# A change to a kernel

A Trainium2 kernel in raw Bass. Each change is traced through the code before it is run; then its result is given, and at the end why.

## The inputs

From the reference program:

~~~python
kernel_name = 'mk_macaron_d2_jaxref_r4_6ea76e'
~~~

The reference program's inputs, by name, type and shape:

~~~text
L0_attn_x: float32 [8, 1024, 256]
L0_attn_w_qkv: float32 [256, 768]
L0_attn_w_out: float32 [256, 256]
L0_attn_b_out: float32 [256]
L0_ffn_Wr: float32 [256, 8]
L0_ffn_br: float32 [8]
L0_ffn_W_up: float32 [4, 256, 682]
L0_ffn_b_up: float32 [4, 682]
L0_ffn_W_down: float32 [8, 682, 256]
L0_ffn_b_down: float32 [8, 256]
L1_attn_ln_gamma: float32 [256]
L1_attn_ln_beta: float32 [256]
L1_attn_in_proj_w: float32 [1024, 256]
L1_attn_conv_w: float32 [512, 1, 4]
L1_attn_conv_b: float32 [512]
L1_attn_x_proj_w: float32 [96, 512]
L1_attn_dt_proj_w: float32 [512, 64]
L1_attn_dt_proj_b: float32 [512]
L1_attn_A_log: float32 [512, 16]
L1_attn_D: float32 [512]
L1_attn_out_proj_w: float32 [256, 512]
L1_ffn_W_r: float32 [256, 256]
L1_ffn_W_k: float32 [256, 256]
L1_ffn_W_v: float32 [256, 256]
L1_ffn_mu_r: float32 [256]
L1_ffn_mu_k: float32 [256]
~~~

## The kernel

This version passes the check below. Parts that the changes do not touch are left out, as marked.

~~~python
import concourse.bass as bass
from concourse import mybir
from contextlib import ExitStack
fp32 = mybir.dt.float32
bf16 = mybir.dt.bfloat16
i32 = mybir.dt.int32
ACT = mybir.ActivationFunctionType
ALU = mybir.AluOpType
AX = mybir.AxisListType
P = 128
B, L, D = 8, 1024, 256
N_TOK = B * L
LT = L // P
DH = D // P
TILES = N_TOK // P
BANK = 512
# ... lines 17 to 23 left out
def hold(eng, sem, value, passed):
    eng.wait_ge(sem, value)
    eng.sem_inc(passed, 1)
class Link:
    def __init__(self, eng, sem):
        self.eng, self.sem, self.base, self.n = eng, sem, 0, 0
    def at(self, base):
        self.base, self.n = base, 0
# ... lines 32 to 37 left out
    def step(self, ins):
        self.inc(ins)
        self.wait()
class Pool_:
# ... lines 42 to 48 left out
    def sb(self, name, shape, dt=fp32):
        return self.ctx.enter_context(self.nc.sbuf_tensor(f"{self.stage}_{name}", shape, dt))
    def ps(self, name, shape, dt=fp32):
        return self.ctx.enter_context(self.nc.psum_tensor(f"{self.stage}_{name}", shape, dt))
    def sem(self, name):
        self.all_sems.append(self.nc.alloc_semaphore(f"{self.stage}_{name}"))
        return self.all_sems[-1]
    def sems(self, name, n=2):
        return [self.sem(f"{name}{u}") for u in range(n)]
# ... lines 58 to 64 left out
        ins = dve.bn_aggr(mv[:, t, :], stats[:, t, :])
# ... lines 66 to 71 left out
        ins = dve.tensor_scalar(xn[:, t, :], x[:, t, :], mv[:, t, 0:1], rstd[:, t:t + 1],
                                ALU.subtract, ALU.mult)
# ... lines 74 to 90 left out
def moe_router(nc, tag, x_in, x_out, xn_dram, Wr, br, consts, logit):
    with ExitStack() as ctx:
# ... lines 93 to 106 left out
        consts_loaded = a.sem("consts_loaded")
# ... lines 108 to 112 left out
        d_step, g_step, passed = a.sem("d_step"), a.sem("g_step"), a.sem("passed")
# ... lines 114 to 185 left out
def moe_choose(nc, tag, xn_dram, st_dram, consts, logit, slots):
    with ExitStack() as ctx:
# ... lines 188 to 193 left out
        mx = a.sb("mx", [P, TILES])
        den = a.sb("den", [P, TILES])
        rden = a.sb("rden", [P, TILES])
        S = a.sb("S", [P, E, TILES])
# ... lines 198 to 223 left out
        consts_loaded = a.sem("consts_loaded")
# ... lines 225 to 230 left out
        d_step = a.sem("d_step")
# ... lines 232 to 342 left out
def moe_ffn(nc, tag, x_out, xn_dram, Wup, bup, Wdown, bdown, consts, slots):
    HALF, HT = 512, 4
    IT = 2 * GS
    with ExitStack() as ctx:
# ... lines 347 to 361 left out
        ident_loaded, bu_loaded, ones_ready = a.sem("ident_loaded"), a.sem("bu_loaded"), a.sem("ones_ready")
# ... lines 363 to 368 left out
        gate_ready, bu_ready, passed = a.sem("gate_ready"), a.sem("bu_ready"), a.sem("passed")
        with nc.Block() as block:
# ... lines 371 to 384 left out
            def _(pool):
# ... lines 386 to 403 left out
                def add(n, m):
# ... lines 405 to 526 left out
NH, HD = 16, 16
GH = 4
GROUPS = B * NH // GH
HG = NH // GH
AUG = 2 * HD
PARTS = 3
QREP = (3, 2, 1)
SK = 6 * HD
def qkv(nc, tag, x_in, qs, ks, vs, Wqkv, consts):
    with ExitStack() as ctx:
# ... lines 537 to 549 left out
        va = [a.sb(f"va{u}", [P, HG, LT, GH, AUG]) for u in range(2)]
# ... lines 551 to 553 left out
        consts_loaded = a.sem("consts_loaded")
# ... lines 555 to 560 left out
        d_step, g_step, passed = a.sem("d_step"), a.sem("g_step"), a.sem("passed")
        QP = 2 * DH * 2
        with nc.Block() as block:
            @block.sync
            def _(sp):
                sp.dma_start(ident[:, :], consts["ident"]).then_inc(consts_loaded, 16)
                sp.dma_start(w[:, :, :], Wqkv.rearrange("(h p) e -> p h e", p=P)).then_inc(consts_loaded, 16)
                with sp.Fori(0, B // 2) as i:
                    for u in range(2):
                        sp.wait_ge(xn_ready, 2 * i)
                        sp.dma_start(xt[u][:, :, :], rows(x_in, 2 * i + u)).then_inc(x_loaded[u], 16)
                        for c in range(QP):
                            n = (2 * i + u) * QP + c
                            sp.wait_ge(part3, n + 1)
                            src = (qs, ks)[c // 4].rearrange("b k (h p) t -> b h k p t", p=P)
                            for k in range(PARTS):
                                dst = src[2 * i + u][(c // 2) % 2][k]
# ... lines 578 to 587 left out
            def _(act):
                with act.Fori(0, B // 2) as i:
                    for u in range(2):
# ... lines 591 to 596 left out
                        for c in range(QP):
# ... lines 598 to 600 left out
                            act.copy(part[c % 4][0][:, :], psQ[c % 4][:, :]).then_inc(part1, 1)
                            if c:
                                act.wait_ge(rest1, n)
                                act.copy(part[(c - 1) % 4][1][:, :], rest[(c - 1) % 4][:, :]).then_inc(part2, 1)
                        act.wait_ge(rest1, (b + 1) * QP)
                        act.copy(part[3][1][:, :], rest[3][:, :]).then_inc(part2, 1)
            @block.gpsimd
            def _(pool):
# ... lines 609 to 612 left out
                with pool.Fori(0, B // 2) as i:
                    for u in range(2):
# ... lines 615 to 618 left out
                        for c in range(QP):
                            pool.wait_ge(part2, b * QP + c + 1)
                            pool.tensor_tensor(part[c % 4][2][:, :], rest[c % 4][:, :], part[c % 4][1][:, :],
                                               ALU.subtract).then_inc(part3, 1)
            @block.tensor
            def _(pe):
                pe.wait_ge(consts_loaded, 32)
                with pe.Fori(0, B // 2) as i:
# ... lines 627 to 648 left out
            def _(dve):
                link = Link(dve, d_step)
                dve.wait_ge(g_step, 3)
                with dve.Fori(0, B // 2) as i:
                    for u in range(2):
# ... lines 654 to 656 left out
                        norm_stats(dve, link, xt[u], stats[u], mv[u], stats_ready, passed)
# ... lines 658 to 661 left out
                        for c in range(QP):
                            dve.wait_ge(part1, b * QP + c + 1)
                            dve.wait_ge(part3, b * QP + max(c - 3, 0))
                            dve.tensor_tensor(rest[c % 4][:, :], psQ[c % 4][:, :], part[c % 4][0][:, :],
                                              ALU.subtract).then_inc(rest1, 1)
                        dve.wait_ge(v_stored[u], 16 * i)
                        for c in range(LT // 2):
                            dve.wait_ge(v_ready, 4 * b + c + 1)
                            for g in range(HG):
                                ins = dve.tensor_copy(
# ... lines 672 to 743 stand in the diff
                            for dst, src, which in ((qst, qs, p), (kst, ks, r)):
                                v = src[:, which, heads, :].rearrange("b (x d) t -> b d x t", d=HD)[b]
# ... lines 746 to 925 stand in the diff
        w = a.sb("w", [P, DH, D])
        bb = a.sb("bb", [P, D])
        xt = [a.sb(f"xt{u}", [P, LT, D]) for u in range(2)]
        o = [a.sb(f"o{u}", [P, DH, L]) for u in range(2)]
        y = [a.sb(f"y{u}", [P, LT, D]) for u in range(2)]
        ps = [a.ps(f"ps{k}", [P, 2, D]) for k in range(4)]
        consts_loaded = a.sem("consts_loaded")
        x_loaded, o_loaded, y_stored = a.sems("x_loaded"), a.sems("o_loaded"), a.sems("y_stored")
        ps_ready, xb_ready, y_ready = a.sem("ps_ready"), a.sem("xb_ready"), a.sem("y_ready")
        with nc.Block() as block:
            @block.sync
            def _(sp):
                sp.dma_start(w[:, :, :], Wout.rearrange("(h p) e -> p h e", p=P)).then_inc(consts_loaded, 16)
                sp.dma_start(bb[:, :], bout.rearrange("(o e) -> o e", o=1).to_broadcast([P, D])).then_inc(consts_loaded, 16)
                with sp.Fori(0, B // 2) as i:
                    for u in range(2):
                        sp.wait_ge(y_ready, 4 * 2 * i)
                        sp.dma_start(xt[u][:, :, :], rows(x_in, 2 * i + u)).then_inc(x_loaded[u], 16)
                        sp.dma_start(o[u][:, :, :], oT.rearrange("b (h p) t -> b p h t", p=P)[2 * i + u]).then_inc(o_loaded[u], 16)
            @block.scalar
            def _(act):
                with act.Fori(0, B // 2) as i:
# ... lines 948 to 953 left out
            def _(pool):
                pool.wait_ge(consts_loaded, 32)
                with pool.Fori(0, B // 2) as i:
                    for u in range(2):
                        pool.wait_ge(x_loaded[u], 16 * i + 16)
                        pool.wait_ge(y_stored[u], 16 * i)
                        pool.tensor_tensor(y[u][:, :, :], xt[u][:, :, :],
                                           bb[:, :].rearrange("p (o d) -> p o d", o=1).to_broadcast([P, LT, D]),
                                           ALU.add).then_inc(xb_ready, 1)
            @block.tensor
            def _(pe):
                pe.wait_ge(consts_loaded, 32)
                with pe.Fori(0, B // 2) as i:
# ... lines 967 to 977 left out
            def _(dve):
                with dve.Fori(0, B // 2) as i:
                    for u in range(2):
                        dve.wait_ge(xb_ready, 2 * i + u + 1)
                        for k in range(LT // 2):
                            dve.wait_ge(ps_ready, 4 * (2 * i + u) + k + 1)
                            dve.tensor_tensor(y[u][:, 2 * k:2 * k + 2, :], y[u][:, 2 * k:2 * k + 2, :], ps[k][:, :, :],
                                              ALU.add).then_inc(y_ready, 1)
def channel_mix(nc, tag, x_in, x_out, WrT, WkT, WvT, mu, consts):
    with ExitStack() as ctx:
# ... lines 988 to 1000 left out
        before = a.sb("before", [P, 2, DH, L])
# ... lines 1002 to 1011 left out
        consts_loaded = a.sem("consts_loaded")
# ... lines 1013 to 1017 left out
        r_ready, sg_ready, v_ready, y_ready = a.sem("r_ready"), a.sem("sg_ready"), a.sem("v_ready"), a.sem("y_ready")
        xo_ready = a.sem("xo_ready")
        d_step, g_step, passed = a.sem("d_step"), a.sem("g_step"), a.sem("passed")
# ... lines 1021 to 1048 left out
                def step(b, u, i, last):
                    if not last:
                        rstds(b + 1)
                    pool.wait_ge(v_ready, 4 * b)
                    for c in range(4):
                        pool.wait_ge(kr_ready, 4 * b + c + 1)
                        pool.tensor_tensor(ka[:, c // 2, (c % 2) * BANK:(c % 2 + 1) * BANK], kr[c][:, :], kr[c][:, :],
                                           ALU.mult).then_inc(ka_ready, 1)
                    pool.wait_ge(xo_stored[u], 16 * i)
                    for c in range(4):
                        pool.wait_ge(y_ready, 4 * b + c + 1)
                        pool.tensor_tensor(xo[u][:, c, :], y[:, c, :],
                                           xt[u][:, 2 * c:2 * c + 2, :].rearrange("p t d -> p (t d)"),
                                           ALU.add).then_inc(xo_ready, 1)
# ... lines 1063 to 1080 left out
                def step(b, u, i, last):
                    for c in range(4):
                        act.wait_ge(k_ready, 4 * b + c + 1)
                        act.wait_ge(ka_ready, 4 * b)
                        act.activation(kr[c][:, :], psK[c % 2][:, :], ACT.Relu).then_inc(kr_ready, 1)
                    for c in range(4):
                        act.wait_ge(r_ready, 4 * b + c + 1)
                        act.wait_ge(y_ready, 4 * b)
                        act.activation(sg[:, c, :], psR[c % 2][:, :], ACT.Sigmoid).then_inc(sg_ready, 1)
                    if not last:
                        turned(b + 1)
                    act.wait_ge(xo_ready, 4 * b + 4)
                    act.dma_start(rows(x_out, b), xo[u][:, :, :].rearrange("p c (j d) -> p (c j) d", d=D)).then_inc(xo_stored[u], 16)
# ... lines 1094 to 1117 left out
                def step(b, u, i, last):
                    if not last:
                        normed(b + 1, 1 - u, i + u)
                        mixed(b + 1, 1 - u)
                    dve.wait_ge(xo_ready, 4 * b)
                    for c in range(4):
                        dve.wait_ge(v_ready, 4 * b + c + 1)
                        dve.wait_ge(sg_ready, 4 * b + c + 1)
                        dve.scalar_tensor_tensor(y[:, c, :], psV[c % 2][:, :], 0.5, sg[:, c, :],
                                                 ALU.mult, ALU.mult).then_inc(y_ready, 1)
# ... lines 1128 to 1174 left out
def mamba_inputs(nc, tag, x_in, x_res, stk, brep, crep, ucd, zsd, w, consts):
    with ExitStack() as ctx:
# ... lines 1177 to 1185 left out
        at = 2 * DH
# ... lines 1187 to 1215 left out
        ps = [a.ps(f"ps{k}", [P, L]) for k in range(3)]
        sems = {n: a.sem(n) for n in (
# ... lines 1218 to 1221 left out
        S = sems
# ... lines 1223 to 1284 left out
                def step(b):
                    for j in range(IT_):
                        n = IT_ * b + j
                        pool.wait_ge(S["ln_ready"], n + 1)
                        pool.wait_ge(S["pos_ready"], n + 1)
                        pool.wait_ge(S["rest1"], 2 * n)
                        pool.tensor_tensor(dl[0][:, :], pos[:, :], ln[:, :], ALU.add).then_inc(S["dl_ready"], 1)
                        pool.wait_ge(S["dl_ready"], n + 1)
                        pool.tensor_tensor(dl[1][:, :], dl[0][:, :], uc[:, j, :], ALU.mult).then_inc(S["du_ready"], 1)
                        for q in range(2):
                            pool.wait_ge(S["part2"], 2 * n + q + 1)
                            pool.tensor_tensor(part[q][2][:, :], rest[q][:, :], part[q][1][:, :],
                                               ALU.subtract).then_inc(S["part3"], 1)
# ... lines 1298 to 1376 left out
                def step(b):
                    for j in range(IT_):
                        u = j % 2
                        dve.wait_ge(S["c0_ready"], IT_ * b + j + 1)
                        link.at(TAP0 + (TAPS - 2) * (IT_ * b + j))
                        for k in range(1, TAPS):
                            ins = dve.scalar_tensor_tensor(cv[u][:, :], ub[u][:, k:k + L], tap(j, k), cv[u][:, :],
                                                           ALU.mult, ALU.add)
                            if k < TAPS - 1:
                                ins.then_inc(S["c_step"], 1)
                                dve.wait_ge(S["c_step"], (TAPS - 2) * (IT_ * b + j) + k)
                        ins.then_inc(S["cv_ready"], 1)
# ... lines 1389 to 1462 left out
def mamba_scan(nc, tag, stk, brep, crep, yd, w_alog, consts):
    with ExitStack() as ctx:
# ... lines 1465 to 1482 left out
        consts_loaded, aneg_ready = a.sem("consts_loaded"), a.sem("aneg_ready")
# ... lines 1484 to 1486 left out
        y_ready, ys_ready, passed = a.sem("y_ready"), a.sem("ys_ready"), a.sem("passed")
# ... lines 1488 to 1521 left out
                def step(m, b, u, i, jj, v):
                    act.copy(acur[v][:, :], aneg[:, bass.ds((2 * jj + v) * SG, SG)]).then_inc(acur_ready, 1)
                    act.wait_ge(acur_ready, m + 1)
                    for r in range(SG):
                        n = SG * m + r
                        act.wait_ge(d_ready, n + 1)
                        act.wait_ge(hs_ready, scans_before(b, jj, v, r))
                        act.activation(dA[r % 2][:, :], psD[:, :], ACT.Exp, scale=acur[v][:, r:r + 1]).then_inc(dA_ready, 1)
                    out(m, v, jj, b)
# ... lines 1531 to 1572 left out
                def step(m, b, u, i, jj, v):
                    dve.wait_ge(bc_loaded[u], 32 * i + 32)
                    for r in range(SG):
                        n = SG * m + r
                        dve.wait_ge(u_ready, n + 1)
                        dve.tensor_tensor(dB[r % 2][:, :], psU[r % 2][:, :], br[u][:, :], ALU.mult).then_inc(dB_ready, 1)
                        dve.wait_ge(dB_ready, n + 1)
                        dve.wait_ge(dA_ready, n + 1)
                        k = SG * v + r
                        dve.wait_ge(hc_ready, SG * (NSTK * b + 2 * jj) + max(k - 3, 0))
                        dve.tensor_tensor_scan(hs[r][:, :], dA[r % 2][:, :], dB[r % 2][:, :], 0.0, ALU.mult,
                                               ALU.add).then_inc(hs_ready, 1)
# ... lines 1585 to 1587 left out
                def step(m, b, u, i, jj, v):
                    pool.wait_ge(y_ready, NSTK * b + 2 * jj)
                    for r in range(SG):
                        pool.wait_ge(hs_ready, SG * m + r + 1)
                        pool.tensor_tensor(hc[SG * v + r][:, :], hs[r][:, :], cr[u][:, :], ALU.mult).then_inc(hc_ready, 1)
                stacks(pool, step)
def mamba_output(nc, tag, x_res, x_out, yd, ucd, zsd, w_outT, d_vec):
    with ExitStack() as ctx:
# ... lines 1596 to 1602 left out
        ps = [a.ps(f"ps{k}", [P, 2, D]) for k in range(4)]
        consts_loaded = a.sem("consts_loaded")
        in_loaded, x_loaded, x_stored = a.sems("in_loaded"), a.sems("x_loaded"), a.sems("x_stored")
        skip_ready, gated_ready, ps_ready, x_ready = (a.sem(n) for n in ("skip_ready", "gated_ready", "ps_ready", "x_ready"))
        passed = a.sem("passed")
        with nc.Block() as block:
            @block.sync
            def _(sp):
                sp.dma_start(w[:, :, :], w_outT.rearrange("(h p) e -> p h e", p=P)).then_inc(consts_loaded, 16)
                sp.dma_start(dv[:, :], d_vec).then_inc(consts_loaded, 16)
                def load(b, u):
                    for dst, src in ((y, yd), (uc, ucd), (zs, zsd)):
                        sp.dma_start(dst[u][:, :, :], src.rearrange("b (j p) t -> b p j t", p=P)[b]).then_inc(in_loaded[u], 16)
                    sp.dma_start(xt[u][:, :, :], rows(x_res, b)).then_inc(x_loaded[u], 16)
# ... lines 1617 to 1631 left out
            def _(pool):
                with pool.Fori(0, B // 2) as i:
                    for u in range(2):
                        for j in range(IT_):
                            pool.wait_ge(skip_ready, IT_ * (2 * i + u) + j + 1)
                            pool.tensor_tensor(y[u][:, j, :], y[u][:, j, :], zs[u][:, j, :], ALU.mult).then_inc(gated_ready, 1)
            @block.tensor
            def _(pe):
                pe.wait_ge(consts_loaded, 32)
                with pe.Fori(0, B // 2) as i:
# ... lines 1642 to 1653 left out
            def _(dve):
                dve.wait_ge(consts_loaded, 32)
                def skips(b, i, u):
                    dve.wait_ge(in_loaded[u], 48 * i + 48)
                    for j in range(IT_):
                        dve.scalar_tensor_tensor(y[u][:, j, :], uc[u][:, j, :], dv[:, j:j + 1], y[u][:, j, :],
                                                 ALU.mult, ALU.add).then_inc(skip_ready, 1)
                def sums(b, i, u):
                    dve.wait_ge(x_loaded[u], 16 * i + 16)
                    for k in range(LT // 2):
                        dve.wait_ge(ps_ready, 4 * b + k + 1)
                        dve.tensor_tensor(xt[u][:, 2 * k:2 * k + 2, :], xt[u][:, 2 * k:2 * k + 2, :], ps[k][:, :, :],
                                          ALU.add).then_inc(x_ready, 1)
                skips(0, 0, 0)
                with dve.Fori(0, B // 2 - 1) as i:
                    for u in range(2):
                        skips(2 * i + u + 1, i + u, 1 - u)
                        sums(2 * i + u, i, u)
                skips(B - 1, B // 2 - 1, 1)
                sums(B - 2, B // 2 - 1, 0)
                sums(B - 1, B // 2 - 1, 1)
def constants():
    import numpy as np
    p, r = np.arange(P), np.arange(XR)
    same = (p[:, None] // 16 == p[None, :] // 16)
    col = np.arange(512)
    s, c = col // (E * 16), col % 16
    return {
        "ident": np.eye(P, dtype=np.float32),
# ... lines 1683 to 1691 stand in the diff
        "gather_d": (p[:, None] // NS == p[None, :GD]).astype(np.float32),
        "pcol": p[:, None].astype(np.float32),
        "trow": np.broadcast_to((4 * c + s).astype(np.dtype("bfloat16")), (P, 512)).copy(),
    }
def laid_out(inputs):
    import numpy as np
    w = {k: np.asarray(v) for k, v in inputs.items()}
    out = {}
    out["x"] = w["L0_attn_x"].reshape(N_TOK, D)
    for n in ("Wr", "br", "W_up", "W_down", "b_down"):
        out[n] = w["L0_ffn_" + n]
    bu = np.zeros((NG, FT * P), np.float32)
# ... lines 1704 to 1708 left out
    out["mu"] = np.stack([w["L1_ffn_mu_r"].reshape(DH, P), w["L1_ffn_mu_k"].reshape(DH, P)]).transpose(2, 0, 1).reshape(P, 2 * DH)
# ... lines 1710 to 1712 left out
    w_dt = np.zeros((XR, DI), np.float32)
# ... lines 1714 to 1718 left out
    out["vec"] = np.concatenate([tiles(m["ln_gamma"]), tiles(m["ln_beta"]), taps, tiles(m["conv_b"]), tiles(m["dt_proj_b"])], 1)
    out["d_vec"] = tiles(m["D"])
    out["alog"] = m["A_log"].reshape(NGRP, P).T
    return {k: np.ascontiguousarray(v) for k, v in out.items()}
def build(nc, x, out, w, c):
    def dram(name, shape, dt=fp32):
        return nc.dram_tensor(name, shape, dt).ap()
    x1, x2, x3, x4, x5, res = (dram(n, [N_TOK, D]) for n in ("x1", "x2", "x3", "x4", "x5", "res"))
    table = dram("table", [N_TOK, ROW])
    scores = dram("scores", [P, 512])
# ... lines 1729 to 1734 stand in the diff
    experts = [w[n] for n in ("Wr", "br", "W_up", "b_up", "W_down", "b_down")]
# ... lines 1736 to 1742 stand in the diff
    mamba_inputs(nc, "s1", x4, res, stk, brep, crep, ucd, zsd, w, c)
    mamba_scan(nc, "s2", stk, brep, crep, yd, w["alog"], c)
    mamba_output(nc, "s3", res, x5, yd, ucd, zsd, w["w_mout"], w["d_vec"])
    channel_mix(nc, "c2", x5, out, *mixing, c)
def kernel(**inputs):
    import numpy as np
    import concourse.bacc as bacc
    from concourse.bass_utils import run_bass_kernel_spmd
    nc = bacc.Bacc("TRN2", target_bir_lowering=False, num_devices=1)
    arrays = {}
    def given(name, a):
        arrays[name] = np.ascontiguousarray(a)
        return nc.dram_tensor(name, a.shape, mybir.dt.from_np(a.dtype), kind="ExternalInput").ap()
# ... lines 1756 to 1761 left out
~~~

## The check

Each version is built for the chip and then run in the instruction-level simulator with its race detector on. The run must end, and the outputs must be finite and agree with the reference within bounds. A version can fail by a data race, a semaphore race, a deadlock, NaN or inf, wrong values, a read of memory that it has not written, or a refusal by the build. The simulator fills memory that was never written with NaN and refuses most reads of bytes that still belong to an earlier tile. The race detector takes semaphore waits and drains, with what follows from them, as order. Queue order serves between TensorE's matmuls and transposes, except in the row-tile case below; on another engine it does not order a compute instruction's write after an earlier compute instruction's read, whatever the distance. It also counts as data races, when nothing orders them, two engines on one PSUM bank and 32-partition quadrant, reads included; two matmuls from different row tiles of one tiling mode into one bank and quadrant; and two Pool instructions in which different Q7 cores both read or both write the same 16 partitions, the cores being counted from each operand's start partition. A wait on an engine's compute instruction covers its earlier compute instructions. Most reads of SBUF or PSUM bytes last written under another tensor's name are refused, padding included.

## Change 1, to the kernel above

~~~diff
--- before.py
+++ after.py
@@ -672,72 +672,80 @@
                                     va[u][:, g, 2 * c:2 * c + 2, :, 0:HD],
                                     psV[c % 2][:, :].rearrange("p (j g h d) -> p g j h d", j=2, g=HG, d=HD)[:, g])
                             ins.then_inc(v_copied, 1)
-def attention(nc, tag, qs, ks, vs, oT, consts):
+def attention(nc, tag, qs, ks, vs, oT, rdd, consts):
     with ExitStack() as ctx:
         a = Pool_(nc, ctx, tag)
         identb = a.sb("identb", [P, P], bf16)
-        later_k = a.sb("later_k", [P, P], bf16)
-        later_q = a.sb("later_q", [P, P], bf16)
-        pick = a.sb("pick", [P, P])
+        later = a.sb("later", [P, L])
         qst = [a.sb(f"qst{u}", [P, GH, L], bf16) for u in range(HG)]
         kst = [a.sb(f"kst{u}", [P, GH, L], bf16) for u in range(HG)]
         va = [a.sb(f"va{u}", [P, LT, GH, AUG]) for u in range(HG)]
-        NW = 8
-        wt = [a.sb(f"wt{k}", [P, BANK]) for k in range(NW)]
-        mx = a.sb("mx", [P, GH * LT])
+        NW = 4
+        wt = [a.sb(f"wt{k}", [P, GH, BANK]) for k in range(NW)]
+        masked = [a.sb(f"masked{k}", [P, L]) for k in range(2)]
+        mx = [a.sb(f"mx{k}", [P, GH * LT]) for k in range(2)]
         mrest = a.sb("mrest", [P, GH * LT])
         mp = a.sb("mp", [P, PARTS, GH * LT], bf16)
         mT = a.sb("mT", [PARTS * GH * LT, P], bf16)
-        oS = [a.sb(f"oS{u}", [P, L]) for u in range(2)]
-        rd = a.sb("rd", [P, L])
+        NO = 3
+        oS = [a.sb(f"oS{u}", [P, L]) for u in range(NO)]
+        den = [a.sb(f"den{u}", [GH * LT, P]) for u in range(2)]
+        rden = [a.sb(f"rden{u}", [GH * LT, P]) for u in range(2)]
+        rd = [a.sb(f"rd{u}", [P, L]) for u in range(2)]
         on = [a.sb(f"on{u}", [P, L]) for u in range(2)]
         psM = [a.ps(f"psM{k}", [P, 2 * BANK]) for k in range(2)]
         psE = [a.ps(f"psE{k}", [P, BANK]) for k in range(2)]
         psO = a.ps("psO", [P, L])
         consts_loaded, ones_ready = a.sem("consts_loaded"), a.sem("ones_ready")
         loaded = a.sems("loaded", HG)
-        m_ready, m_used = a.sem("m_ready"), a.sem("m_used")
-        mp_ready, m_loaded = a.sem("mp_ready"), a.sem("m_loaded")
-        e_ready, w_ready, w_used = a.sem("e_ready"), a.sem("w_ready"), a.sem("w_used")
-        o_copied = a.sem("o_copied")
+        m_ready, m_used, mp_ready, m_loaded = (a.sem(n) for n in ("m_ready", "m_used", "mp_ready", "m_loaded"))
+        e_ready, w_ready, sel_ready, w_used = (a.sem(n) for n in ("e_ready", "w_ready", "sel_ready", "w_used"))
+        o_copied, r_ready = a.sem("o_copied"), a.sem("r_ready")
+        den_loaded, rden_stored, rd_loaded = a.sems("den_loaded"), a.sems("rden_stored"), a.sems("rd_loaded")
         on_ready, o_stored = a.sem("on_ready"), a.sems("o_stored")
-        d_step, passed = a.sem("d_step"), a.sem("passed")
+        d_step = a.sem("d_step")
         UNITS = [(kt, max(q, kt * P), q + BANK) for kt in range(LT) for q in range(0, L, BANK) if q + BANK > kt * P]
         NU = len(UNITS)
-        NE = NU * GH
+        DIAGS = [n for n, (kt, q0, _) in enumerate(UNITS) if q0 == kt * P]
+        HALF_DONE = [max(n for n, (_, q0, _) in enumerate(UNITS) if q0 // BANK == h) for h in range(2)]
         TILES_M = [(x, j) for j in reversed(range(LT)) for x in range(GH)]
-        total_e, total_m = sum(q1 - q0 for _, q0, q1 in UNITS), sum(j + 1 for _, j in TILES_M)
-        plan, done, k = [], 0, 0
-        for kt, q0, q1 in UNITS:
-            done += q1 - q0
-            n = []
-            while k < len(TILES_M) and sum(j + 1 for _, j in TILES_M[:k + 1]) <= 1.12 * total_m * done / total_e:
-                n.append(k)
+        N_M = len(TILES_M)
+        LAG = 2
+        INV_AT = 24
+        PARTS_AT = 2
+        def use_of(g, k):
+            return (N_M + 1) * g + k - (1 if g and k < PARTS_AT else 0)
+        def use_of_parts(g):
+            return (N_M + 1) * g + N_M + (PARTS_AT if g < GROUPS - 1 else 0)
+        uses = {use_of(g, k): (g, k) for g in range(GROUPS) for k in range(N_M)}
+        uses.update({use_of_parts(g): (g, N_M) for g in range(GROUPS)})
+        N_USES = len(uses)
+        AHEAD = 1.3
+        per_group = sum(GH * (q1 - q0) for _, q0, q1 in UNITS)
+        upto, done, k, work = [], 0, 0, 0
+        def cost(u):
+            return (TILES_M[uses[u][1]][1] + 1) * P if uses[u][1] < N_M else 0
+        for s in range(-1, GROUPS * NU * GH):
+            if s >= 0:
+                _, q0, q1 = UNITS[s // GH % NU]
+                done += q1 - q0
+            while k < N_USES and work + cost(k) <= done + AHEAD * per_group:
+                work += cost(k)
                 k += 1
-            plan.append(n)
-        plan[-1] += list(range(k, len(TILES_M)))
-        N_M = len(TILES_M)
-        SUM_AT = len(plan[0])
-        def base(g):
-            return N_M + 1 if isinstance(g, int) and g == 0 else N_M + (N_M + 2) * g
-        def all_steps(eng, step):
-            step(0, 0, 0, first=True)
-            with eng.Fori(0, B - 1) as b:
-                for h in range(1, HG + 1):
-                    step(HG * b + h, b + h // HG, h % HG)
-            for h in range(1, HG):
-                step(HG * (B - 1) + h, B - 1, h, last=(h == HG - 1))
-        def sums_used(g):
-            if isinstance(g, int) and g >= GROUPS - 2:
-                return base(GROUPS - 1) + (g - (GROUPS - 2)) + 1
-            return N_M + (N_M + 2) * (g + 1) + SUM_AT + 1
+            upto.append(k)
+        upto[-1] = N_USES
+        def sel_count(g, n):
+            return len(DIAGS) * g + sum(d <= n for d in DIAGS)
         with nc.Block() as block:
             @block.sync
             def _(sp):
-                for dst, src in ((identb, "identb"), (later_k, "later_k"), (later_q, "later_q"), (pick, "pick")):
-                    sp.dma_start(dst[:, :], consts[src]).then_inc(consts_loaded, 16)
-                def load(b, hg):
+                sp.dma_start(identb[:, :], consts["identb"]).then_inc(consts_loaded, 16)
+                sp.dma_start(later[:, :], consts["later_row"]).then_inc(consts_loaded, 16)
+                def load(g):
+                    b, hg = g // HG, g % HG
                     heads = slice(hg * GH * HD, (hg + 1) * GH * HD)
+                    if g >= HG:
+                        sp.wait_ge(w_used, NU * (g - HG + 1))
                     row = 0
                     for p, rep in enumerate(QREP):
                         for r in range(rep):
@@ -746,180 +754,204 @@
                                 sp.dma_start(dst[hg][row:row + HD, :, :], v).then_inc(loaded[hg], 16)
                             row += HD
                     sp.dma_start(va[hg][:, :, :, :].rearrange("p t h a -> p (t h a)"), vs[:, hg][b]).then_inc(loaded[hg], 16)
-                def maxima(g, hg):
-                    sp.wait_ge(m_used, base(g))
+                def maxima(g):
                     n = GH * LT
+                    sp.wait_ge(m_used, use_of_parts(g) + 1)
                     for p in range(PARTS):
-                        sp.dma_start(qst[hg][SK + p:SK + p + 1, :, :].rearrange("o x (j t) -> o (x j) t", t=P),
+                        sp.dma_start(qst[g % HG][SK + p:SK + p + 1, :, :].rearrange("o x (j t) -> o (x j) t", t=P),
                                      mT[p * n:(p + 1) * n, :]).then_inc(m_loaded, 16)
-                def store(g, b, hg):
-                    u = hg % 2
-                    hold(sp, on_ready, g + 1, passed)
+                def sums(g):
+                    u = g % 2
+                    sp.wait_ge(o_copied, 2 * (g + 1))
+                    if g >= 2:
+                        sp.wait_ge(r_ready, g - 1)
                     for x in range(GH):
-                        sp.dma_start(oT[b][(hg * GH + x) * HD:(hg * GH + x + 1) * HD, :],
+                        row = AUG * x + HD
+                        sp.dma_start(den[u][LT * x:LT * (x + 1), :],
+                                     oS[g % NO][row:row + 1, :].rearrange("o (j t) -> o j t", t=P)).then_inc(den_loaded[u], 16)
+                def store_inverse(g):
+                    u = g % 2
+                    sp.wait_ge(r_ready, g + 1)
+                    sp.dma_start(rdd.rearrange("g x (j t) -> g (x j) t", t=P)[g], rden[u][:, :]).then_inc(rden_stored[u], 16)
+                def load_inverse(g):
+                    u = g % 2
+                    sp.wait_ge(rden_stored[u], 16 * (g // 2 + 1))
+                    if g >= 2:
+                        sp.wait_ge(on_ready, 4 * (g - 1))
+                    for x in range(GH):
+                        sp.dma_start(rd[u][AUG * x:AUG * x + HD, :],
+                                     rdd[g][x:x + 1, :].broadcast_to([HD, L])).then_inc(rd_loaded[u], 16)
+                def store(g):
+                    u, hg = g % 2, g % HG
+                    sp.wait_ge(on_ready, 4 * (g + 1))
+                    for x in range(GH):
+                        sp.dma_start(oT[g // HG][(hg * GH + x) * HD:(hg * GH + x + 1) * HD, :],
                                      on[u][AUG * x:AUG * x + HD, :]).then_inc(o_stored[u], 16)
-                def step(g, b, hg, first=False, last=False):
-                    if not isinstance(g, int) or g + HG - 1 < GROUPS:
-                        if not first:
-                            hold(sp, w_used, NU * g, passed)
-                        load(b + (hg + HG - 1) // HG, (hg + HG - 1) % HG)
-                    if not last:
-                        maxima(g + 1, (hg + 1) % HG)
-                    if not first:
-                        store(g - 1, b if hg else b - 1, (hg - 1) % HG)
-                for hg in range(HG - 1):
-                    load(0, hg)
-                maxima(0, 0)
-                all_steps(sp, step)
-                store(GROUPS - 1, B - 1, HG - 1)
+                for g in range(HG - 1):
+                    load(g)
+                maxima(0)
+                sp.wait_ge(ones_ready, HG + 2)
+                for g in range(GROUPS + 2):
+                    if 1 <= g <= GROUPS:
+                        sums(g - 1)
+                    if g + HG - 1 < GROUPS:
+                        load(g + HG - 1)
+                    if 1 <= g <= GROUPS:
+                        store_inverse(g - 1)
+                    if 2 <= g:
+                        store(g - 2)
+                    if g + 1 < GROUPS:
+                        maxima(g + 1)
+                    if 1 <= g <= GROUPS:
+                        load_inverse(g - 1)
                 for u in range(2):
                     sp.wait_ge(o_stored[u], 16 * GH * GROUPS // 2)
             @block.gpsimd
             def _(pool):
                 for u in range(HG):
                     pool.memset(kst[u][SK:SK + 32, :, :], 1.0).then_inc(ones_ready, 1)
-                def output(g, b, hg):
-                    u = hg % 2
-                    pool.wait_ge(m_used, sums_used(g))
-                    pool.wait_ge(o_stored[u], 16 * GH * (2 * b + hg // 2))
-                    pool.tensor_tensor(on[u][:, :], oS[u][:, :], rd[:, :], ALU.mult).then_inc(on_ready, 1)
-                with pool.Fori(0, B - 1) as b:
-                    for hg in range(HG):
-                        output(HG * b + hg, b, hg)
-                for hg in range(HG):
-                    output(HG * (B - 1) + hg, B - 1, hg)
+                pool.wait_ge(ones_ready, HG)
+                for u in range(2):
+                    pool.memset(rd[u][:, :], 0.0).then_inc(ones_ready, 1)
+                pool.wait_ge(ones_ready, HG + 2)
+                def output(g, c):
+                    u, cols = g % 2, slice(c * L // 4, (c + 1) * L // 4)
+                    if c == 0:
+                        pool.wait_ge(rd_loaded[u], 16 * GH * (g // 2 + 1))
+                        if g >= 2:
+                            pool.wait_ge(o_stored[u], 16 * GH * (g // 2))
+                    pool.tensor_tensor(on[u][:, cols], oS[g % NO][:, cols], rd[u][:, cols], ALU.mult).then_inc(on_ready, 1)
+                for g in range(GROUPS + 2):
+                    for i, n in enumerate(DIAGS):
+                        if g < GROUPS:
+                            k = NU * g + n
+                            pool.wait_ge(w_ready, GH * (k + 1))
+                            w = wt[k % NW][:, :, 0:P]
+                            pool.affine_select(w, w, [[0, GH], [1, P]], ALU.is_ge, 0.0, base=0,
+                                               channel_multiplier=-1).then_inc(sel_ready, 1)
+                        if g >= 2 and i < 4:
+                            output(g - 2, i)
             @block.scalar
             def _(act):
-                def copy_o(g, hg):
-                    act.wait_ge(w_used, NU * (g + 1))
-                    act.wait_ge(on_ready, g if hg == 0 else g - 1)
-                    act.copy(oS[hg % 2][:, :], psO[:, :]).then_inc(o_copied, 1)
-                def step(g, b, hg, first=False, last=False):
+                def copy_o(g, h):
+                    act.wait_ge(w_used, NU * g + HALF_DONE[h] + 1)
+                    if g >= NO and h == 0:
+                        act.wait_ge(on_ready, 4 * (g - NO + 1))
+                    act.copy(oS[g % NO][:, h * BANK:(h + 1) * BANK], psO[:, h * BANK:(h + 1) * BANK]).then_inc(o_copied, 1)
+                for g in range(GROUPS):
                     for n, (kt, q0, q1) in enumerate(UNITS):
                         k = NU * g + n
-                        if not first or n >= 2:
-                            act.wait_ge(w_used, k - 1)
+                        if k >= NW:
+                            act.wait_ge(w_used, k - NW + 1)
                         for x in range(GH):
                             act.wait_ge(e_ready, k * GH + x + 1)
-                            act.activation(wt[(n * GH + x) % NW][:, 0:q1 - q0], psE[x % 2][:, 0:q1 - q0], ACT.Exp,
+                            act.activation(wt[k % NW][:, x, 0:q1 - q0], psE[x % 2][:, 0:q1 - q0], ACT.Exp,
                                            scale=HD ** -0.5).then_inc(w_ready, 1)
-                        if n == 0 and not first:
-                            copy_o(g - 1, (hg - 1) % HG)
-                all_steps(act, step)
-                copy_o(GROUPS - 1, HG - 1)
+                            if x == 1 and n == LAG and g:
+                                copy_o(g - 1, 1)
+                            if x == 1 and n == HALF_DONE[0] + LAG + 1:
+                                copy_o(g, 0)
+                copy_o(GROUPS - 1, 1)
             @block.vector
             def _(dve):
                 link = Link(dve, d_step)
-                def maximum(start, parity, n, k):
+                dve.wait_ge(consts_loaded, 32)
+                def maximum(g, k, u):
                     x, j = TILES_M[k]
-                    dve.wait_ge(m_ready, start + n + 1)
-                    dve.tensor_reduce(mx[:, x * LT + j:x * LT + j + 1], psM[(parity + n) % 2][:, 0:(j + 1) * P],
-                                      AX.X, ALU.max).then_inc(m_used, 1)
-                def parts(start, parity, n, g):
+                    w = (j + 1) * P
+                    dve.wait_ge(m_ready, u + 1)
+                    dve.tensor_tensor_reduce(masked[u % 2][:, 0:w], psM[u % 2][:, 0:w], later[:, L - w:], 1.0, -3e38,
+                                             ALU.add, ALU.max, mx[g % 2][:, x * LT + j:x * LT + j + 1]).then_inc(m_used, 1)
+                def negated(g, u):
+                    m = mx[g % 2]
                     link.at(3 * g)
-                    dve.wait_ge(m_used, start + n)
-                    link.step(dve.tensor_scalar(mp[:, 0, :], mx[:, :], -1.0, None, ALU.mult))
-                    link.step(dve.scalar_tensor_tensor(mrest[:, :], mx[:, :], -1.0, mp[:, 0, :], ALU.mult, ALU.subtract))
+                    dve.wait_ge(m_used, u + 1)
+                    link.step(dve.tensor_scalar(mp[:, 0, :], m[:, :], -1.0, None, ALU.mult))
+                    link.step(dve.scalar_tensor_tensor(mrest[:, :], m[:, :], -1.0, mp[:, 0, :], ALU.mult, ALU.subtract))
                     link.step(dve.tensor_copy(mp[:, 1, :], mrest[:, :]))
                     dve.tensor_tensor(mp[:, 2, :], mrest[:, :], mp[:, 1, :], ALU.subtract).then_inc(mp_ready, 1)
-                    dve.wait_ge(m_ready, start + n + 1)
-                    dve.wait_ge(m_loaded, 16 * PARTS * g)
-                    dve.tensor_copy(mT[:, :], psM[(parity + n) % 2][0:PARTS * GH * LT, 0:P]).then_inc(m_used, 1)
-                def sums(start, parity, n, g):
-                    dve.wait_ge(m_ready, start + n + 1)
-                    dve.wait_ge(on_ready, g)
-                    dve.reciprocal(rd[:, :], psM[(parity + n) % 2][:, :]).then_inc(m_used, 1)
-                def step(g, b, hg, first=False, last=False):
-                    start, parity, n = base(g), int(first), 0
-                    for u in range(NU):
-                        if u == 1 and not first:
-                            sums(start, parity, n, g - 1)
-                            n += 1
-                        for k in [] if last else plan[u]:
-                            maximum(start, parity, n, k)
-                            n += 1
-                    if not last:
-                        parts(start, parity, n, g + 1)
-                for k in range(N_M):
-                    maximum(0, 0, k, k)
-                parts(0, 0, N_M, 0)
-                all_steps(dve, step)
-                sums(base(GROUPS - 1), 0, 1, GROUPS - 1)
+                def transposed(g, u):
+                    dve.wait_ge(m_ready, u + 1)
+                    if g:
+                        dve.wait_ge(m_loaded, 16 * PARTS * g)
+                    dve.tensor_copy(mT[:, :], psM[u % 2][0:PARTS * GH * LT, 0:P]).then_inc(m_used, 1)
+                def inverse(g):
+                    u = g % 2
+                    dve.wait_ge(den_loaded[u], 16 * GH * (g // 2 + 1))
+                    if g >= 2:
+                        dve.wait_ge(rden_stored[u], 16 * (g // 2))
+                    dve.reciprocal(rden[u][:, :], den[u][:, :]).then_inc(r_ready, 1)
+                for u in range(N_USES):
+                    g, k = uses[u]
+                    if k < N_M:
+                        maximum(g, k, u)
+                        if k == N_M - 1:
+                            negated(g, u)
+                        if k == INV_AT and g >= 2:
+                            inverse(g - 2)
+                    else:
+                        transposed(g, u)
+                inverse(GROUPS - 2)
+                inverse(GROUPS - 1)
             @block.tensor
             def _(pe):
-                def maximum(start, parity, n, k, hg):
+                def maximum(g, k, u):
                     x, j = TILES_M[k]
-                    ps = psM[(parity + n) % 2]
-                    if not isinstance(start, int) or start + n >= 2:
-                        pe.wait_ge(m_used, start + n - 1)
+                    if k == 0:
+                        pe.wait_ge(loaded[g % HG], LOADS * (g // HG + 1))
+                    if u >= 2:
+                        pe.wait_ge(m_used, u - 1)
                     for c in range(0, (j + 1) * P, BANK):
                         r = min(BANK, (j + 1) * P - c)
-                        diag = c + r == (j + 1) * P
-                        ins = pe.matmul(ps[:, c:c + r], qst[hg][0:SK, x, j * P:(j + 1) * P], kst[hg][0:SK, x, c:c + r],
-                                        start=True, stop=not diag)
-                        if diag:
-                            ins = pe.matmul(ps[:, c + r - P:c + r], identb[:, :], later_k[:, :], start=False, stop=True)
+                        ins = pe.matmul(psM[u % 2][:, c:c + r], qst[g % HG][0:SK, x, j * P:(j + 1) * P],
+                                        kst[g % HG][0:SK, x, c:c + r], start=True, stop=True)
                     ins.then_inc(m_ready, 1)
-                def parts(start, parity, n, g):
+                def parts(g, u):
                     pe.wait_ge(mp_ready, g + 1)
-                    pe.wait_ge(m_used, start + n - 1)
-                    pe.matmul(psM[(parity + n) % 2][0:PARTS * GH * LT, 0:P], mp[:, :, :].rearrange("p k n -> p (k n)"),
+                    pe.wait_ge(m_used, u - 1)
+                    pe.matmul(psM[u % 2][0:PARTS * GH * LT, 0:P], mp[:, :, :].rearrange("p k n -> p (k n)"),
                               identb[:, :], start=True, stop=True).then_inc(m_ready, 1)
-                def sums(start, parity, n, g, hg):
-                    pe.wait_ge(o_copied, g + 1)
-                    pe.wait_ge(m_used, start + n - 1)
-                    for c in range(0, L, BANK):
-                        ins = pe.matmul(psM[(parity + n) % 2][:, c:c + BANK], pick[:, :], oS[hg % 2][:, c:c + BANK],
-                                        start=True, stop=True)
-                    ins.then_inc(m_ready, 1)
-                def scores(g, hg, n, first):
+                def maxima(s):
+                    for u in range(upto[s], upto[s + 1]) if s >= 0 else range(upto[0]):
+                        g, k = uses[u]
+                        if k < N_M:
+                            maximum(g, k, u)
+                        else:
+                            parts(g, u)
+                def score(k, x):
+                    g, (kt, q0, q1) = k // NU, UNITS[k % NU]
+                    s = k * GH + x
+                    if s >= 2:
+                        pe.wait_ge(w_ready, s - 1)
+                    pe.matmul(psE[x % 2][:, 0:q1 - q0], kst[g % HG][0:SK + PARTS, x, kt * P:(kt + 1) * P],
+                              qst[g % HG][0:SK + PARTS, x, q0:q1], start=True, stop=True).then_inc(e_ready, 1)
+                def values(k):
+                    g, n = k // NU, k % NU
                     kt, q0, q1 = UNITS[n]
+                    if n in DIAGS:
+                        pe.wait_ge(sel_ready, sel_count(g, n))
+                    else:
+                        pe.wait_ge(w_ready, GH * (k + 1))
+                    if kt == 0 and g:
+                        pe.wait_ge(o_copied, 2 * (g - 1) + q0 // BANK + 1)
                     for x in range(GH):
-                        if not first or n or x >= 2:
-                            pe.wait_ge(w_ready, (NU * g + n) * GH + x - 1)
-                        diag = q0 == kt * P
-                        ins = pe.matmul(psE[x % 2][:, 0:q1 - q0], kst[hg][0:SK + PARTS, x, kt * P:(kt + 1) * P],
-                                        qst[hg][0:SK + PARTS, x, q0:q1], start=True, stop=not diag)
-                        if diag:
-                            ins = pe.matmul(psE[x % 2][:, 0:P], identb[:, :], later_q[:, :], start=False, stop=True)
-                        ins.then_inc(e_ready, 1)
-                def values(g, hg, n):
-                    kt, q0, q1 = UNITS[n]
-                    pe.wait_ge(w_ready, (NU * g + n + 1) * GH)
+                        ins = pe.matmul(psO[AUG * x:AUG * (x + 1), q0:q1], va[g % HG][:, kt, x, :],
+                                        wt[k % NW][:, x, 0:q1 - q0], start=(kt == 0), stop=(kt == q1 // P - 1))
+                    ins.then_inc(w_used, 1)
+                LOADS = 16 * (2 * sum(QREP) + 1)
+                pe.wait_ge(consts_loaded, 32)
+                pe.wait_ge(ones_ready, HG + 2)
+                maxima(-1)
+                for k in range(GROUPS * NU):
+                    if k % NU == 0:
+                        pe.wait_ge(m_loaded, 16 * PARTS * (k // NU + 1))
                     for x in range(GH):
-                        ins = pe.matmul(psO[AUG * x:AUG * (x + 1), q0:q1], va[hg][:, kt, x, :],
-                                        wt[(n * GH + x) % NW][:, 0:q1 - q0], start=(kt == 0),
-                                        stop=(kt == q1 // P - 1))
-                    ins.then_inc(w_used, 1)
-                def step(g, b, hg, first=False, last=False):
-                    start, parity, m = base(g), int(first), 0
-                    pe.wait_ge(m_loaded, 16 * PARTS * (g + 1))
-                    if not last:
-                        pe.wait_ge(loaded[(hg + 1) % HG], LOADS * (b + (hg + 1) // HG + 1))
-                    for n in range(NU):
-                        scores(g, hg, n, first)
-                        if n == 0 and not first:
-                            values(g - 1, (hg - 1) % HG, NU - 1)
-                        if n == 1 and not first:
-                            sums(start, parity, m, g - 1, (hg - 1) % HG)
-                            m += 1
-                        if n:
-                            values(g, hg, n - 1)
-                        for k in [] if last else plan[n]:
-                            maximum(start, parity, m, k, (hg + 1) % HG)
-                            m += 1
-                    if not last:
-                        parts(start, parity, m, g + 1)
-                LOADS = 16 * (2 * sum(QREP) + 1)
-                pe.wait_ge(consts_loaded, 16 * 4)
-                pe.wait_ge(ones_ready, HG)
-                pe.wait_ge(loaded[0], LOADS)
-                for k in range(N_M):
-                    maximum(0, 0, k, k, 0)
-                parts(0, 0, N_M, 0)
-                all_steps(pe, step)
-                values(GROUPS - 1, HG - 1, NU - 1)
-                sums(base(GROUPS - 1), 0, 1, GROUPS - 1, HG - 1)
+                        score(k, x)
+                        maxima(k * GH + x)
+                        if x == 1 and k >= LAG:
+                            values(k - LAG)
+                for k in range(GROUPS * NU - LAG, GROUPS * NU):
+                    values(k)
 def project_out(nc, tag, x_in, x_out, oT, Wout, bout):
     with ExitStack() as ctx:
         a = Pool_(nc, ctx, tag)
@@ -1683,9 +1715,7 @@
         "same16": same.astype(np.float32),
         "below16": (same & (p[:, None] < p[None, :])).astype(np.float32),
         "identb": np.eye(P).astype(np.dtype("bfloat16")),
-        "later_k": np.where(p[None, :] > p[:, None], -4e10, 0).astype(np.dtype("bfloat16")),
-        "later_q": np.where(p[:, None] > p[None, :], -4e10, 0).astype(np.dtype("bfloat16")),
-        "pick": ((p[:, None] // AUG == p[None, :] // AUG) & (p[:, None] % AUG == HD)).astype(np.float32),
+        "later_row": np.where(np.arange(L)[None, :] - (L - P) > p[:, None], -4e10, 0).astype(np.float32),
         "pick_b": (r[:, None] == DTR + p[None, :] % NS).astype(np.float32),
         "pick_c": (r[:, None] == DTR + NS + p[None, :] % NS).astype(np.float32),
         "spread": np.concatenate([(r[:, None] % SD == GD * k + p[None, :] // NS) for k in range(SG)], 1).astype(np.dtype("bfloat16")),
@@ -1729,6 +1759,7 @@
     qs, ks = dram("qs", [B, PARTS, D, L], bf16), dram("ks", [B, PARTS, D, L], bf16)
     vs = dram("vs", [B, HG, P, LT * GH * AUG])
     oT = dram("oT", [B, D, L])
+    rdd = dram("rdd", [GROUPS, GH, L])
     stk = dram("stk", [B, 2, PARTS, DI, L], bf16)
     brep, crep = dram("brep", [B, P, L]), dram("crep", [B, P, L])
     ucd, zsd, yd = (dram(n, [B, DI, L]) for n in ("ucd", "zsd", "yd"))
@@ -1736,7 +1767,7 @@
     mixing = [w[n] for n in ("W_r", "W_k", "W_v", "mu")]
     moe(nc, "m1", x, x1, table, scores, *experts, c)
     qkv(nc, "a1", x1, qs, ks, vs, w["w_qkv"], c)
-    attention(nc, "a2", qs, ks, vs, oT, c)
+    attention(nc, "a2", qs, ks, vs, oT, rdd, c)
     project_out(nc, "a3", x1, x2, oT, w["w_out"], w["b_out"])
     moe(nc, "m2", x2, x3, table, scores, *experts, c)
     channel_mix(nc, "c1", x3, x4, *mixing, c)
~~~

### Trace

1. Hunks in order.
 - `attention` gains `rdd`. `later_k/later_q/pick` go; `later` [P,L] fp32 comes. `wt` becomes 4 x [P,GH,BANK]; new `masked`, two `mx`, three `oS`, `den`, `rden`, two `rd`. PSUM stays psM 2x2 banks, psE 2x1, psO 2 banks.
 - New semaphores `sel_ready, r_ready, den_loaded, rden_stored, rd_loaded`. All queues are unrolled over GROUPS=32 groups.
 - SP: `sums`, `store_inverse`, `load_inverse`. Pool: affine_select on diagonals, output in 4 pieces. ACT: copy_o by halves. DVE: tensor_tensor_reduce with mask. PE: a flat schedule with LAG 2.
 - Constants: `later_row`. `build` adds `rdd`.

2. Space, bytes per partition. identb 256, later 4096, qst 4x8192=32768, kst 32768, va 4 x (8*4*32*4=4096)=16384, wt 4x8192=32768, masked 8192, mx 256, mrest 128, mp 192, mT 256, oS 12288, den and rden 4x512=2048, rd 8192, on 8192. The sum is 158784, well under about 208 KiB. PSUM: 4+2+2 = 8 banks, which is exactly full.

3. Units. kt 0..3 give q0=kt*128 to 512 and 512..1024; kt 4..7 give one each. NU=12. n: 0(0,0,512) 1(0,512) 2(1,128) 3(1,512) 4(2,256) 5(2,512) 6(3,384) 7(3,512) 8(4,512) 9(5,640) 10(6,768) 11(7,896). DIAGS: 0,2,4,6,8,9,10,11, eight in all. n=1 has q0=512 against kt*P=0, so it is no diagonal. HALF_DONE: half 0 gives 6, half 1 gives 11. Every unit with q0//512=0 ends at n=6, so correct.

4. Maxima use indices. N_M=32. use_of(0,k)=k for 0..31. use_of_parts(0)=32+2=34. use_of(1,0)=33-1=32, use_of(1,1)=33, use_of(1,2)=35, use_of(1,31)=64. parts(1)=33+32+2=67; group 2: 66-1=65, 66, then 68. It is a bijection. Last: parts(31)=33*31+32=1055, with use_of(31,31)=1054; N_USES=1056. Complete.

5. Parts: `negated(g,u)` runs after k=31. DVE waits m_used>=u+1, covering its own reductions. mx is doubled, so group 1's k 0,1 write mx[1]. mx[g%2] is rewritten by group g+2 while negated(g) reads it; both are DVE. Is that write after read ordered? negated(g) precedes `link.step`s; its last reader of mx is the second step, whose completion is waited for. Closed. mp rewritten by negated(g+1): the PE read of mp in parts(g) gave m_ready, and DVE's `transposed(g)` waited for it. mp[:,2] reads mrest without a wait after it; later DVE rewrites mrest at g+1, while parts(g) waits mp_ready and DVE waits m_ready from it. Closed.

6. `masked[u % 2]` is rewritten by use u+2: write after write on DVE, with no own-queue wait. DVE waits m_ready>=u+3; PE issued use u+2 after `m_used >= u+1`, which is the completion of use u. Closed. The dummy out and mask input: psM and `later`, one PSUM input and one SBUF, legal. The operand order `(out, in0, in1, scale, scalar, op0, op1, accum)` fits the -3e38 seed. Width w: `later[:, L-w:]`, column c corresponds to c+L-w; masked where c+L-w-(L-P)>p, i.e. c-(w-P)>p: the diagonal tile, right.

7. Maxima over k<=q with the stabiliser equal to the masked maximum. Scores in psE are no longer masked: kst·qst minus the row's masked maximum, so upper-diagonal entries may be positive before Exp. exp(0.25*difference) overflows only past a difference of about 355. The x input is normalised and the weights are unseen; q·k differences of that size would be unusual. Even inf would be replaced by affine_select rather than multiplied. A check on inf on the way might object, but only for extreme scores.

8. affine_select: pattern [[0,GH],[1,P]], value = q - key partition, kept where >=0. wt partitions are keys, the free axis queries; `wt[...][:, :, 0:P]` covers q0..q0+127 with q0=kt*P. Right mask. Elements in place, same partitions per core. Pool waits w_ready for GH*(k+1). Consecutive selects on the same Q7 cores: two Pool selects on different buffers. Write after write on wt slot between Pool and ACT: ACT waits w_used>=k-NW+1, PE values waits sel_ready. Does PE on a diagonal wait cover w_ready of non-diagonal columns? The select waited for all. Closed.

9. sel_count(g,n)=8g + diagonals up to n. Pool increments once for each in order. Good. Non-diagonal n=1 waits w_ready 4(k+1).

10. PE scores: psE[x%2], s>=2 waits w_ready>=s-1, i.e. ACT finished s-2. Good. ACT waits e_ready k*4+x+1. ACT w_used>=k-3 at unit k: PE values(k-4), issued at unit k-2. Fine. The wait for m_loaded 48*(g+1) at the start of g: SP maxima(g) needs m_used > use_of_parts(g), and PE must have issued it before. `upto` allows 1.3 groups ahead. Cost per group of maxima: 4*128*36=18432; per_group = 4*(512+512+384+512+256+512+128+512+512+384+256+128)=4*4608=18432. Equal. At s=-1 budget 1.3*18432=23961 includes group 0 and about 0.3 of group 1: past parts(0) at u=34. The costs of k=0..3 are 4*1024=4096, giving 18432+4096=22528 and one more at j=6 (896) = 23424. So upto[0] is 37, beyond 34. At the start of each g, work reaches about g+1.3 groups, so parts(g) was issued. Good.

11. The index question: `upto` is filled for s=-1 first, so upto[0] is s=-1's, upto[s+1] is s's. `range(upto[s], upto[s+1])` and done counts per s. Consistent.

12. Ahead deadlock test: maxima(g+1) at k=0 waits `loaded[(g+1)%4]`. SP load(g+3) in iteration g requires w_used>=NU*g. During PE's prologue group 1 is needed: loads 0..2 are preloaded. But SP `maxima(0)` waits for m_used>=35, needing PE uses to 34; these include group 1's k 0,1, preloaded. Fine. At PE group g (0.7 on), maxima(g+2) begins; it needs load(g+2), issued in SP iteration g-1. That iteration first runs sums(g-2), which needs o_copied 2(g-1), done at unit LAG of group g-1; store_inverse(g-2), see step 13; maxima(g); load_inverse. For 32 groups no load after 31.

13. store_inverse(g-1) in SP iteration g needs r_ready>=g, i.e. DVE inverse(g-1), which sits after use_of(g+1,24). SP iteration g earlier than maxima(g+1). DVE reaches use (g+1,24) needing PE at it: PE reaches group g+1's use 24 (j=1 region; 24/4=6, j=7-6=1), its cumulative cost 4*128*(8+7+6+5+4+3)+256=16896+256=17152, 0.93 group. Work (g+1).93 group <= done+1.3, so done≥g+0.63. So PE issues it during group g at 0.63. It needs loaded for g+1: load(g+1) in iteration g-2. DVE before it: transposed(g) at use after (g+1,1), needing m_loaded 48g, SP maxima(g-1), iteration g-2. Good. Then maxima(g+1) on SP needs parts(g+1), in group g at about 0.7 plus two tiles of g+2: cost 8192/4=2048, 0.11, so done≥g+0.81. Those tiles need load(g+2), iteration g-1. Good. Inverse(g-1) at DVE waits den_loaded for g-1: SP sums(g-1) at iteration g start, before the store. It needs o_copied 2g, ACT at unit 2 of group g. PE runs to unit 2 freely. Does PE blocked on m_used of later uses hold ACT? DVE blocked in inverse(g-1) waits for sums(g-1) and, through `rden_stored`, for store_inverse(g-3), issued earlier in SP iteration g-2. SP iteration g must be reached: iteration g-1 ends with maxima(g), in group g-1, load_inverse, whose `on_ready >= 4*(g'-1)`, g'=g-2... for load_inverse(g-2): on_ready 4(g-3), meaning output(g-4). Fine.

14. Store(g-2) in SP iteration g needs on_ready 4(g-1), i.e. Pool output(g-2), which Pool interleaves in its iteration g at DIAGS i=0..3, n=0,2,4,6 of group g. Pool needs rd_loaded of g-2: SP load_inverse(g-2) at iteration g-1's end. PE must reach unit 6 of g before store(g-2) finishes, then SP runs maxima(g+1) at 0.81. But load(g+3) precedes. PE values need sel_ready, and Pool output(g-2,0) waits rd_loaded after maxima(g), which PE already passed before starting g. No cycle. ACT copy_o(g,0), unit 9, waits on_ready 4(g-2): output(g-3). Fine. In the tail g=32,33: Pool outputs 30 and 31; SP iteration 32: sums(31), store_inverse(31) needs inverse(31), DVE inverse(30) first needs den_loaded, done at iteration 31. DVE's inverse(29) sits at use (31,24), SP iteration 30's store. Good.

15. den semaphores: den[u] rewritten at sums(g) after r_ready>=g-1, inverse(g-2) done. rden rewritten after rden_stored 16*(g//2). rd written after on_ready of g-2. oS[g%3] rewritten by copy_o(g,0) after on_ready 4(g-2) = output(g-3); does it also cover the SP den read of oS(g-3)? Output waited rd_loaded, after store_inverse, after den_loaded was seen by DVE at r_ready. Closed. copy_o(g,1) follows.
 on[u] at c==0 waits o_stored 64*(g//2); pieces 1-3 follow on the same queue.

16. Unwritten bytes: rd rows HD..AUG memset to 0 and rows 0..15 loaded. The memset against load_inverse: SP waits ones_ready HG+2. oS rows 16..31 come from va's AUG columns, ones or zeros, written in qkv. Division of rows 16+ is not stored. den DMA shape: dst [8,128], source [1,8,128]; three dims against two, the same element count. Source dim 0 is one partition, legal; the earlier mT copy used `(x j) t`, with a mismatched rank likewise. There, `"o x (j t) -> o (x j) t"` against [n,128] also mixes ranks.

17. PSUM banks: psO half 0 copied by ACT (`copy_o(g,0)`, w_used 12g+7) while PE writes half 1: different banks. PE values for kt=0 wait: q0=0: o_copied>=2(g-1)+1; q0=512: 2(g-1)+2. Do units 7..11 write only half 1? Yes. copy_o(g-1,1) at unit LAG with x==1 needs w_used 12g, issued by PE at k=12g+1, x=1 (values(12g-1)). PE at unit 12g+2 x==1 issues values(12g), needing o_copied 2g-1, done in group g-1. values(12g+1) at unit 3 needs 2g: ACT at unit 2 x=1. ACT there waits w_used 12g only. Fine. copy_o(g,0) at unit 9, x=1: w_used 12g+7, PE values(6) at unit 8. Good.
 Column tiles 32x with K=128: one row tile. Start flags: each x has its own quadrant, kt=0 clears per bank and quadrant; q halves are separate banks. stop at kt==q1//P-1: 3 and 7. But n=0 then n=2..: the accumulation stays in the bank. Fine.

18. kst/qst reload: load(g) waits w_used 12(g-3), so values(g-4) done, and scores with it; maxima reads are earlier on PE. mT rewritten after m_loaded 48g; but m_loaded is one semaphore with three DMAs, waited in full. qst row writes SK+p by maxima(g): old readers are scores of g-4. Could load's 14-row reload touch those rows? QREP fills 96 rows only. `m_loaded` sequence: maxima(g+1) issued after m_used of transposed(g+1), which waited 48(g+1). Ordered increments. loaded[hg]: next load after w_used of values, PE having waited. o_stored[u]: store(g) after on_ready(g), whose Pool waited. rden_stored, den_loaded likewise.

19. PE's `m_used >= u-1` protects psM[u%2], used by u-2. Good. Each PE group's first maximum waits loaded; ones_ready HG+2 covers the kst memset. ACT's first trips with k<4 wait nothing on wt. ACT's reads of psE are ordered by e_ready.
 The final semaphore waits: SP ends on o_stored 64*16=1024 each.

20. Weighing: each slot and wait checked closes. The riskiest new access is the rewrite of `oS[g % NO]` while SP's den DMA or Pool may read it; `act.wait_ge(on_ready, 4 * (g - NO + 1))` closes it through `rd_loaded` and `r_ready`. Left open are exp of unmasked scores and the builder's view of affine_select and tensor_tensor_reduce, where nothing printed shows a refusal. The forecast is a pass.

Verdict before the run: it passes the check (chance of passing: 70 in 100).

### Result

The version passed the check. It also gave the right result on a Trainium2 chip.

## Why change 1 passed

A near version failed with a data race:

~~~text
RaceCondition: Serialization hazard (Pool instruction with Q7 core 0 writing SBUF partitions 96-111 then Pool instruction with Q7 core 6 writing SBUF partitions 96-111): the earlier instruction is Pool instruction #250 and engine Pool is only synchronized with Pool instructions through #246 when the current instruction issues; two Q7 cores both reading, or both writing, the same 16 SBUF partitions at the same time can corrupt data and hang the Pool engine (seen on trn2 hardware). Make the Pool engine wait for the earlier instruction's completion before it issues the current one.
Earlier instruction:
[cut]
~~~

From that version to this one:

~~~diff
--- before.py
+++ after.py
@@ -811,4 +811,5 @@
                 for u in range(HG):
                     pool.memset(kst[u][SK:SK + 32, :, :], 1.0).then_inc(ones_ready, 1)
+                pool.wait_ge(ones_ready, HG)
                 for u in range(2):
                     pool.memset(rd[u][:, :], 0.0).then_inc(ones_ready, 1)
~~~

The easiest place to break is the start-up of the Pool queue. `pool.memset(kst[u][SK:SK + 32, :, :], 1.0)` starts at partition 96, because `SK = 6 * HD` and HD is 16. Counting cores from the operand's start partition, Q7 core 0 writes partitions 96-111. The new `pool.memset(rd[u][:, :], 0.0)` starts at 0 and spans all 128 partitions, so core 6 writes 96-111. The tensors differ, but both instructions write the same 16 partitions from two cores.

The rule comes from the check and the message: Pool must wait for the earlier instruction's completion. The Trainium skill's GPSIMD engine reference adds that consecutive Pool instructions are no barrier between cores.

`pool.wait_ge(ones_ready, HG)` supplies that order. The four kst memsets each add 1, so 4 means all have finished. The near version lacked only this line. Its message names core 0 writing 96-111, then core 6 writing 96-111, with Pool synchronized only through #246. Instruction #250 is likely the last of the four kst memsets, and the later one likely the first rd memset.

After that, `pool.wait_ge(ones_ready, HG + 2)` covers the rd memsets. The selects and the `on` multiplies all start at partition 0, so their core maps agree.

The trace in hindsight. The passing outcome was reached without the deciding check. Step 16 tested the rd memset only against `load_inverse`, and step 19 the kst memset only against PE; neither compared the two on Pool, nor cited `pool.wait_ge(ones_ready, HG)`.

False: step 10 says "upto[0] is 37". The uses are 32 of group 0, five of group 1 (k 0 to 4, work 23424) and `parts(0)`, so 38. Step 18 says "14-row reload"; `load` fills six blocks of 16 rows, 96 in all. Step 12 lists `store_inverse`, `maxima` and `load_inverse` among what the iteration "first runs", but in the code only `sums(g-2)` comes before `load(g+2)`.

Step 16's "ones or zeros" for the AUG columns is a guess about left-out lines. The result settles the doubts on unmasked scores in Exp for these inputs, and on the builder accepting `affine_select` and `tensor_tensor_reduce`.

To carry over. When a change adds a Pool instruction beside one whose operand starts at another partition, count the Q7 cores from each start partition, even for different tensors, and find the completion wait between them wherever two cores both write the same 16 partitions.
